# Ordering the routing scratch against the layernorm staging buffers that share the attention-output tensor

A Trainium2 kernel in raw Bass, reviewed for correctness before it was run.

## The reference

~~~python
import numpy as np
import jax
import jax.numpy as jnp
def _softmax(x, axis=-1):
    return jax.nn.softmax(x, axis=axis)
def _gelu(x):
    return jax.nn.gelu(x, approximate=True)
def _silu(x):
    return jax.nn.silu(x)
def _sigmoid(x):
    return jax.nn.sigmoid(x)
def _layernorm(x, axis=-1, eps=1e-05):
    m = jnp.mean(x, axis=axis, keepdims=True)
    v = jnp.var(x, axis=axis, keepdims=True)
    return (x - m) / jnp.sqrt(v + eps)
def _scatter_add(tgt, idx, src, axis=0):
    return tgt.at[idx].add(src)
def _segment_sum(src, seg, n):
    return jax.ops.segment_sum(src, seg, n)
kernel_name = 'mk_prb_d1_jaxref_r8_b8db9f'
def setup_inputs(seed: int=0):
    np.random.seed(seed)
    _w = jnp.asarray
    def _L0_attn_setup():
        import jax, jax.numpy as jnp
        import numpy as np
        WIDTH = 256
        NUM_HEADS = 16
        HEAD_DIM = WIDTH // NUM_HEADS
        ROPE_DIMS = HEAD_DIM // 2
        WINDOW = 64
        ROPE_BASE = 10000.0
        NEG_INF = -1000000000.0
        def apply_rope(x, dims, offset=0, base=ROPE_BASE):
            L = x.shape[2]
            half = dims // 2
            pos = (offset + jnp.arange(L)).astype(x.dtype)
            inv_freq = jnp.exp(-jnp.log(jnp.asarray(base, x.dtype)) * (jnp.arange(0, dims, 2).astype(x.dtype) / dims))
            theta = pos[:, None] * inv_freq[None, :]
            cos = jnp.cos(theta)[None, None]
            sin = jnp.sin(theta)[None, None]
            x1 = x[..., :half]
            x2 = x[..., half:dims]
            rest = x[..., dims:]
            rx1 = x1 * cos - x2 * sin
            rx2 = x1 * sin + x2 * cos
            return jnp.concatenate([rx1, rx2, rest], axis=-1)
        key = jax.random.key(seed)
        ks = jax.random.split(key, 6)
        B, L, D, hd = (2, 256, WIDTH, HEAD_DIM)
        x = jax.random.normal(ks[0], (B, L, D), dtype=jnp.float32)
        Wq = jax.random.normal(ks[1], (D, D), dtype=jnp.float32) * 0.02
        Wk = jax.random.normal(ks[2], (D, hd), dtype=jnp.float32) * 0.02
        Wv = jax.random.normal(ks[3], (D, hd), dtype=jnp.float32) * 0.02
        Wo = jax.random.normal(ks[4], (D, D), dtype=jnp.float32) * 0.02
        bo = jax.random.normal(ks[5], (D,), dtype=jnp.float32) * 0.02
        return {'x': x, 'Wq': Wq, 'Wk': Wk, 'Wv': Wv, 'Wo': Wo, 'bo': bo}
    _L0_attn_in = _L0_attn_setup()
    def _L0_ffn_setup():
        import jax, jax.numpy as jnp
        import numpy as np
        B, T, D = (2, 128, 256)
        E, F, K = (64, 64, 4)
        S, HS = (2, 64 * 4)
        key = jax.random.key(seed)
        ks = jax.random.split(key, 9)
        s = 0.02
        f32 = jnp.float32
        return {'x': jax.random.normal(ks[0], (B, T, D), f32), 'router_w': jax.random.normal(ks[1], (D, E), f32) * s, 'router_bias': jnp.zeros((E,), f32), 'wg': jax.random.normal(ks[2], (E, D, F), f32) * s, 'wu': jax.random.normal(ks[3], (E, D, F), f32) * s, 'wd': jax.random.normal(ks[4], (E, F, D), f32) * s, 'swg': jax.random.normal(ks[5], (S, D, HS), f32) * s, 'swu': jax.random.normal(ks[6], (S, D, HS), f32) * s, 'swd': jax.random.normal(ks[7], (S, HS, D), f32) * s}
    _L0_ffn_in = _L0_ffn_setup()
    _d = {'L0_attn_x': _L0_attn_in['x'], 'L0_attn_Wq': _L0_attn_in['Wq'], 'L0_attn_Wk': _L0_attn_in['Wk'], 'L0_attn_Wv': _L0_attn_in['Wv'], 'L0_attn_Wo': _L0_attn_in['Wo'], 'L0_attn_bo': _L0_attn_in['bo'], 'L0_ffn_router_w': _L0_ffn_in['router_w'], 'L0_ffn_router_bias': _L0_ffn_in['router_bias'], 'L0_ffn_wg': _L0_ffn_in['wg'], 'L0_ffn_wu': _L0_ffn_in['wu'], 'L0_ffn_wd': _L0_ffn_in['wd'], 'L0_ffn_swg': _L0_ffn_in['swg'], 'L0_ffn_swu': _L0_ffn_in['swu'], 'L0_ffn_swd': _L0_ffn_in['swd']}
    _x0 = _d['L0_attn_x']
    _d['L0_attn_x'] = jax.random.normal(jax.random.fold_in(jax.random.key(seed), 1), (4, 512, 256), dtype=_x0.dtype)
    del _x0
    return _d
def reference(L0_attn_x, L0_attn_Wq, L0_attn_Wk, L0_attn_Wv, L0_attn_Wo, L0_attn_bo, L0_ffn_router_w, L0_ffn_router_bias, L0_ffn_wg, L0_ffn_wu, L0_ffn_wd, L0_ffn_swg, L0_ffn_swu, L0_ffn_swd):
    def _L0_attn_ref(x, Wq, Wk, Wv, Wo, bo):
        import jax, jax.numpy as jnp
        import numpy as np
        WIDTH = 256
        NUM_HEADS = 16
        HEAD_DIM = WIDTH // NUM_HEADS
        ROPE_DIMS = HEAD_DIM // 2
        WINDOW = 64
        ROPE_BASE = 10000.0
        NEG_INF = -1000000000.0
        def apply_rope(x, dims, offset=0, base=ROPE_BASE):
            L = x.shape[2]
            half = dims // 2
            pos = (offset + jnp.arange(L)).astype(x.dtype)
            inv_freq = jnp.exp(-jnp.log(jnp.asarray(base, x.dtype)) * (jnp.arange(0, dims, 2).astype(x.dtype) / dims))
            theta = pos[:, None] * inv_freq[None, :]
            cos = jnp.cos(theta)[None, None]
            sin = jnp.sin(theta)[None, None]
            x1 = x[..., :half]
            x2 = x[..., half:dims]
            rest = x[..., dims:]
            rx1 = x1 * cos - x2 * sin
            rx2 = x1 * sin + x2 * cos
            return jnp.concatenate([rx1, rx2, rest], axis=-1)
        B, L, D = x.shape
        H, hd = (NUM_HEADS, HEAD_DIM)
        scale = hd ** (-0.5)
        q = (x @ Wq).reshape(B, L, H, hd).transpose(0, 2, 1, 3)
        k = (x @ Wk).reshape(B, L, 1, hd).transpose(0, 2, 1, 3)
        v = (x @ Wv).reshape(B, L, 1, hd).transpose(0, 2, 1, 3)
        q = apply_rope(q, ROPE_DIMS)
        k = apply_rope(k, ROPE_DIMS)
        i = jnp.arange(L)[:, None]
        j = jnp.arange(L)[None, :]
        allowed = (i - j >= 0) & (i - j < WINDOW)
        mask = jnp.where(allowed, 0.0, NEG_INF).astype(x.dtype)
        scores = jnp.einsum('bhqd,bkd->bhqk', q, k[:, 0]) * scale
        scores = scores + mask[None, None]
        attn = jax.nn.softmax(scores, axis=-1)
        out = jnp.einsum('bhqk,bkd->bhqd', attn, v[:, 0])
        out = out.transpose(0, 2, 1, 3).reshape(B, L, D)
        return out @ Wo + bo
    def _L0_ffn_ref(x, router_w, router_bias, wg, wu, wd, swg, swu, swd):
        import jax, jax.numpy as jnp
        import numpy as np
        B, T, D = (2, 128, 256)
        E, F, K = (64, 64, 4)
        S, HS = (2, 64 * 4)
        b, t, d = x.shape
        flat = x.reshape(b * t, d)
        n = flat.shape[0]
        logits = flat @ router_w
        scores = jax.nn.softmax(logits, axis=-1)
        _, topk_idx = jax.lax.top_k(logits + router_bias, K)
        topk_scores = jnp.take_along_axis(scores, topk_idx, axis=-1)
        topk_scores = topk_scores / topk_scores.sum(axis=-1, keepdims=True)
        comb = jnp.zeros((n, E), dtype=flat.dtype).at[jnp.arange(n)[:, None], topk_idx].set(topk_scores)
        g = jax.nn.silu(jnp.einsum('nd,edf->nef', flat, wg))
        u = jnp.einsum('nd,edf->nef', flat, wu)
        routed = jnp.einsum('ne,nef,efd->nd', comb, g * u, wd)
        sg = jax.nn.silu(jnp.einsum('nd,sdh->nsh', flat, swg))
        su = jnp.einsum('nd,sdh->nsh', flat, swu)
        shared = jnp.einsum('nsh,shd->nd', sg * su, swd)
        return (routed + shared).reshape(b, t, d)
    x = L0_attn_x
    xn = _layernorm(x, axis=-1)
    x = x + _L0_attn_ref(xn, L0_attn_Wq, L0_attn_Wk, L0_attn_Wv, L0_attn_Wo, L0_attn_bo) + _L0_ffn_ref(xn, L0_ffn_router_w, L0_ffn_router_bias, L0_ffn_wg, L0_ffn_wu, L0_ffn_wd, L0_ffn_swg, L0_ffn_swu, L0_ffn_swd)
    return x
_drawn_inputs = setup_inputs
def setup_inputs(seed=0):
    import zlib
    import numpy as np
    out = dict(_drawn_inputs(seed))
    spreads = {'L0_ffn_router_bias': (0.0, 0.8)}
    factors = {'L0_attn_Wq': 8.0,
     'L0_attn_Wk': 8.0,
     'L0_attn_Wv': 3.671,
     'L0_attn_Wo': 3.648,
     'L0_attn_bo': 45.002,
     'L0_ffn_router_w': 8.0,
     'L0_ffn_wg': 8.0,
     'L0_ffn_wu': 8.0,
     'L0_ffn_wd': 8.0,
     'L0_ffn_swg': 8.0,
     'L0_ffn_swu': 8.0,
     'L0_ffn_swd': 8.0}
    for name, (base, spread) in spreads.items():
        noise = np.random.default_rng([zlib.crc32(name.encode()), seed]).standard_normal(out[name].shape)
        drawn = base * np.exp(spread * noise) if base else spread * noise
        out[name] = jnp.asarray(drawn.astype(out[name].dtype))
    for name, factor in factors.items():
        out[name] = (out[name] * factor).astype(out[name].dtype)
    return out
~~~

## The kernel before

This version failed with a data race:

~~~text
RaceCondition: Single-core race (core 0)
WRITE(aT) without proper synchronization with prior op READ(aT) that updates s_xn0 to 32, but this WRITE only waited on s_xn0 >= 16. The prior op is SDMA packets on HWDGE queue of SP (qSPDynamicHW) engines 0,1,2,3,4,5,6,7,8,9,10,11,12,13,14,15 (#6 on engine 0).
Prior Instruction I-276 :  SP DMACopy wait:S[s_normed]>=12 out=[dt.float32@xn_d_set+262144:[[256, 128], [32768, 4], [1, 256]]] in=[dt.float32@aT_set+2048:[[4096, 128], [256, 4], [1, 256]]] queue=qSPDynamicHW mode=Copy oob_is_err=True cce_op=AluOpType.bypass single_packet=False ant_dge_precooked=True  update:S[s_xn0]+=16
Current Instruction I-610 : DVE TensorTensor out=[dt.float32@aT_set+2048:[[4096, 128], [1, 1024]]] in=[dt.bfloat16@wdn_set+6144:[[16384, 128], [1, 1024]], dt.float32@wdn_set+1024:[[8192, 128], [1, 1024]]] op=AluOpType.mult 
~~~

~~~python
from contextlib import ExitStack
import numpy as np
import concourse.bass as bass
from concourse import mybir
B, L, D = 4, 512, 256
H, HD = 16, 16
ROT = HD // 4
WINDOW = 64
ROPE_BASE = 10000.0
MASKED = -1.0e9
E, F, TOPK = 64, 64, 4
S, HS = 2, 256
P = 128
NT = B * L // P
TPB = L // P
NC = D // P
QB = P // WINDOW
NBLK = (NT * P * TOPK - E) // P + E
NQK = (H + 1) * HD
NPROJ = NQK + HD + E
FC = S * HS // P
SPLIT = 64
MAXROW = 3 * HD
EPS = 1e-5
def layout_constants():
    import ml_dtypes
    pos = np.arange(L, dtype=np.float32)
    inv = np.exp(-np.log(np.float32(ROPE_BASE)) * (np.arange(0, 2 * ROT, 2).astype(np.float32) / np.float32(2 * ROT))).astype(np.float32)
    theta = (pos[:, None] * inv[None, :]).astype(np.float32)
    part = np.arange(P)
    rows = lambda a: np.ascontiguousarray(a.reshape(TPB, P, ROT).transpose(1, 0, 2).reshape(P, TPB * ROT))
    f32 = {
        "ident": np.eye(P),
        "cos": rows(np.cos(theta)),
        "sin": rows(np.sin(theta)),
        "experts": np.tile(np.arange(E), (P, 1)),
        "token": part[:, None] + P * np.arange(NT)[None, :],
        "row": part[:, None],
        "half": (part // F)[:, None],
    }
    q, j = part % WINDOW, np.arange(P)
    band = (j[None, :] > q[:, None]) & (j[None, :] <= q[:, None] + WINDOW)
    first = band & (j[None, :] >= WINDOW)
    top = (part < WINDOW)[:, None]
    cost = lambda ok: np.where(ok, 0.0, MASKED)
    b16 = {
        "identb": np.eye(P),
        "mask": cost(band),
        "mask_first": cost(first),
        "maskT": np.where(top, cost(band), 0.0),
        "maskT_first": np.where(top, cost(first), 0.0),
        "spread": np.tile(np.where(top, np.eye(P)[:, :WINDOW], 0.0), (1, H // 2)),
        "before": (part[:, None] < part[None, :]),
        "ones": np.ones((P, P)),
        "ramp": np.tile(np.arange(P), (P, 1)),
    }
    pack = lambda d, t: ({n: (a.shape[1]) for n, a in d.items()}, np.concatenate([np.asarray(a, np.float32) for a in d.values()], 1).astype(t))
    return pack(f32, np.float32), pack(b16, ml_dtypes.bfloat16)
def build(nc, x, Wq, Wk, Wv, Wo, bo, router_w, router_bias, wg, wu, wd, swg, swu, swd, c32, c16, w32, w16, out):
    f32, f32r, bf16, f16 = mybir.dt.float32, mybir.dt.float32r, mybir.dt.bfloat16, mybir.dt.float16
    i32, u32 = mybir.dt.int32, mybir.dt.uint32
    ALU, ACT, AX = mybir.AluOpType, mybir.ActivationFunctionType, mybir.AxisListType
    pe, dve, act, pool, sp = nc.tensor, nc.vector, nc.scalar, nc.gpsimd, nc.sync
    ctx = ExitStack()
    sems, count, at, seen = {}, {}, {}, {}
    def did(ins, step, item=None, by=1):
        if step not in sems:
            sems[step], count[step] = ctx.enter_context(nc.semaphore("s_" + step)), 0
        ins.then_inc(sems[step], by)
        count[step] += by
        at[step, item] = count[step]
        return ins
    def need(eng, step, item=None):
        v = at[step, item]
        if seen.get((eng.engine, step), 0) < v:
            seen[eng.engine, step] = v
            eng.wait_ge(sems[step], v)
    def landed(ins, step, item=None):
        return did(ins, step, item, 16)
    def sb(name, shape, dt=f32):
        return ctx.enter_context(nc.sbuf_tensor(name, shape, dt))
    bank = [ctx.enter_context(nc.psum_tensor(f"bank{i}", [P, 512], f32)) for i in range(8)]
    cf, cb = sb("cf", [P, c32.shape[1]]), sb("cb", [P, c16.shape[1]], bf16)
    wproj = sb("wproj", [P, NC, NPROJ])
    wsh = sb("wsh", [P, NC, 2, S, HS])
    wshd = sb("wshd", [P, FC, D])
    wo_sb = sb("wo_sb", [P, NC, D])
    wgu = sb("wgu", [P, E * 2 * NC * F])
    wdn = sb("wdn", [P, E // 2 * D])
    xnT = sb("xnT", [P, NC, NT * P])
    aT = sb("aT", [P, NC * NT * P])
    qS = sb("qS", [P, 2, QB, H // 2, WINDOW], f32r)
    kS = sb("kS", [P, 2, WINDOW + L], f32r)
    bias_sb = sb("bias_sb", [P, E])
    pos_f, pos_i = sb("pos_f", [P, NT, TOPK]), sb("pos_i", [P, NT, TOPK], i32)
    gate = sb("gate", [P, NT, TOPK])
    slot_token = sb("slot_token", [P, P], i32)
    wslice = sb("wslice", [1, 2, P], i32)
    halfmask = sb("halfmask", [P, P])
    small = sb("small", [P, 1152])
    arena = sb("arena", [P, 10016])
    xn_d = nc.dram_tensor("xn_d", (NT * P, D), f32, kind="Internal").ap()
    y_d = nc.dram_tensor("y_d", (NBLK * P, D), f32, kind="Internal").ap()
    def columns(t, widths):
        r, o = {}, 0
        for n, w in widths.items():
            r[n] = t[:, o:o + w]
            o += w
        return r
    k32, k16 = columns(cf, w32), columns(cb, w16)
    ident = k32["ident"]
    class Region:
        def __init__(self, t):
            self.t, self.o = t, 0
        def take(self, n, dt=f32):
            words = n if dt in (f32, f32r, i32, u32) else n // 2
            v = self.t[:, self.o:self.o + words]
            self.o += words
            assert self.o <= self.t.shape[1], (self.o, self.t.shape)
            return v if dt == f32 else v.bitcast(dt)
    sm = Region(small)
    stats = sm.take(TPB * 6).rearrange("p (t s) -> p t s", s=6)
    mv = sm.take(NT * 2).rearrange("p (t s) -> p t s", s=2)
    var, rstd, newt = sm.take(NT), sm.take(NT), sm.take(NT)
    top8 = sm.take(NT * 8).rearrange("p (t k) -> p t k", k=8)
    arg8 = sm.take(NT * 8, u32).rearrange("p (t k) -> p t k", k=8)
    pick = sm.take(TOPK * NT).rearrange("p (k t) -> p k t", k=TOPK)
    nblk, ends, starts, cmp = sm.take(E), sm.take(E), sm.take(E), sm.take(E)
    blk_expert, tmp1 = sm.take(1), sm.take(4)
    slot_blk, slot_row = sm.take(NT * TOPK), sm.take(NT * TOPK)
    esum, emax = sm.take(NT), sm.take(NT)
    brow = sm.take(2 * P)
    x_b = x.rearrange("b (t p) d -> b p t d", p=P)
    xio = Region(aT)
    x_in = [xio.take(TPB * D).rearrange("p (t d) -> p t d", d=D) for _ in range(2)]
    x_n = [xio.take(TPB * D).rearrange("p (t d) -> p t d", d=D) for _ in range(2)]
    def load_x(b):
        if b >= 2:
            need(sp, "normed", (b - 2) * TPB + TPB - 1)
        landed(sp.dma_start(x_in[b % 2], x_b[b]), f"x{b % 2}", b)
    load_x(0)
    rows = lambda w: w.rearrange("(p c) n -> p c n", c=NC)
    landed(act.dma_start(cf[:, :], c32), "c32")
    load_x(1)
    col = 0
    for i, (w, n) in enumerate(((Wq, H * HD), (Wk, HD), (Wv, HD), (router_w, E))):
        landed(act.dma_start(wproj[:, :, col:col + n], rows(w)), "wproj", i)
        col += n
    landed(act.dma_start(cb[:, :], c16), "c16")
    landed(act.dma_start(bias_sb[:, :], router_bias.partition_broadcast(P)), "bias")
    ar = Region(arena)
    qk = ar.take(NT * NQK).rearrange("p (t h d) -> p t h d", h=H + 1, d=HD)
    rt = Region(wdn)
    logit = rt.take(NT * E).rearrange("p (t e) -> p t e", e=E)
    biased = rt.take(NT * E).rearrange("p (t e) -> p t e", e=E)
    v0 = ar.take(NT * 32).rearrange("p (t d) -> p t d", d=32)
    v1 = ar.take(NT * 32).rearrange("p (t d) -> p t d", d=32)
    did(pool.memset(v0[:, :, :], 1.0), "v_fill")
    did(pool.memset(v1[:, :, :], 1.0), "v_fill")
    need(pool, "v_fill")
    did(pool.memset(v1[0:WINDOW, :, 0:HD], 0.0), "v_fill")
    def normalize(b):
        need(dve, f"x{b % 2}", b)
        ts = slice(b * TPB, (b + 1) * TPB)
        for t in range(TPB):
            if b:
                need(dve, "moments", b * TPB + t - TPB)
            did(dve.bn_stats(stats[:, t, :], x_in[b % 2][:, t, :]), "stats", b * TPB + t)
        for t in range(TPB):
            need(dve, "stats", b * TPB + t)
            did(dve.bn_aggr(mv[:, b * TPB + t, :], stats[:, t, :]), "moments", b * TPB + t)
        need(dve, "moments", b * TPB + TPB - 1)
        did(dve.tensor_scalar(var[:, ts], mv[:, ts, 1], EPS, None, ALU.add), "var", b)
        need(act, "var", b)
        did(act.activation(newt[:, ts], var[:, ts], ACT.Sqrt), "root", b)
        need(dve, "root", b)
        did(dve.reciprocal(rstd[:, ts], newt[:, ts]), "rs", (b, 0))
        need(dve, "rs", (b, 0))
        did(dve.tensor_tensor(newt[:, ts], rstd[:, ts], rstd[:, ts], ALU.mult), "rs", (b, 1))
        need(dve, "rs", (b, 1))
        did(dve.tensor_tensor(newt[:, ts], newt[:, ts], var[:, ts], ALU.mult), "rs", (b, 2))
        need(dve, "rs", (b, 2))
        did(dve.tensor_scalar(newt[:, ts], newt[:, ts], -0.5, 1.5, ALU.mult, ALU.add), "rs", (b, 3))
        need(dve, "rs", (b, 3))
        did(dve.tensor_tensor(rstd[:, ts], rstd[:, ts], newt[:, ts], ALU.mult), "rs", (b, 4))
        need(dve, "rs", (b, 4))
        if b >= 2:
            need(dve, f"xn{b % 2}", b - 2)
            need(dve, "x_T", (b - 2) * TPB + TPB - 1)
        for t in range(TPB):
            T = b * TPB + t
            did(dve.tensor_scalar(x_n[b % 2][:, t, :], x_in[b % 2][:, t, :], mv[:, T, 0:1], rstd[:, T:T + 1],
                                  ALU.subtract, ALU.mult), "normed", T)
        need(sp, "normed", b * TPB + TPB - 1)
        landed(sp.dma_start(xn_d[b * L:(b + 1) * L, :].rearrange("(t p) d -> p t d", p=P), x_n[b % 2]),
               f"xn{b % 2}", b)
        if b + 2 < B:
            load_x(b + 2)
    def transpose_x(T):
        b, t = divmod(T, TPB)
        need(pe, "c32")
        need(pe, "normed", T)
        if T >= 2:
            need(pe, "xT_out", T - 2)
        for c in range(NC):
            ins = pe.transpose(bank[T % 2][:, c * P:(c + 1) * P], x_n[b % 2][:, t, c::NC], ident)
        did(ins, "x_T", T)
        need(act, "x_T", T)
        did(act.activation(xnT[:, :, T * P:(T + 1) * P], bank[T % 2][:, 0:D].rearrange("p (c n) -> p c n", c=NC),
                           ACT.Copy), "xT_out", T)
    def project(T):
        need(pe, "wproj", 3)
        need(pe, "xT_out", T)
        if T >= 2:
            need(pe, "proj_qk", T - 2)
            need(pe, "proj_v", T - 2)
        o = bank[2 + T % 2]
        for c in range(NC):
            ins = pe.matmul(o[:, 0:NPROJ], xnT[:, c, T * P:(T + 1) * P], wproj[:, c, :],
                            start=c == 0, stop=c == NC - 1)
        did(ins, "proj", T)
        need(act, "proj", T)
        did(act.activation(qk[:, T].rearrange("p h d -> p (h d)"), o[:, 0:NQK], ACT.Copy), "proj_qk", T)
        need(dve, "proj_qk", T)
        if T == 0:
            need(dve, "v_fill")
        did(dve.tensor_copy(logit[:, T, :], o[:, NQK + HD:NPROJ]), "logit", T)
        did(dve.tensor_copy(v0[:, T, 0:HD], o[:, NQK:NQK + HD]), "proj_v", T)
    for b in range(B):
        normalize(b)
        for T in range(b * TPB, (b + 1) * TPB):
            transpose_x(T)
            if T >= 1:
                project(T - 1)
    project(NT - 1)
    wgu_v = wgu[:, :].rearrange("p (e g c f) -> p e g c f", e=E, g=2, c=NC)
    EG = 16
    for i in range(E // EG):
        for g, w in enumerate((wg, wu)):
            for c in range(1):
                src = w[i * EG:(i + 1) * EG].rearrange("e (p c) f -> p e c f", c=NC)
                landed(sp.dma_start(wgu_v[:, i * EG:(i + 1) * EG, g], src), "wgu", (i, g))
    landed(sp.dma_start(wshd[:, :, :], swd.rearrange("s (k p) d -> p (s k) d", p=P)), "wshd")
    for gg in range(4):
        for e in range(2):
            for gh in range(2):
                r = gg * 64 + e * 32 + gh * 16
                h = 2 * (4 * gh + gg) + e
                landed(sp.dma_start(wo_sb[r % P:r % P + HD, r // P, :], Wo[h * HD:(h + 1) * HD, :]), "wo", r)
    onehot = rt.take(TOPK * NT * E, bf16).rearrange("p (k t e) -> p k t e", k=TOPK, e=E)
    member = rt.take(NT * E, bf16).rearrange("p (t e) -> p t e", e=E)
    earlier = rt.take((NT + 1) * E, bf16).rearrange("p (t e) -> p t e", e=E)
    expo = rt.take(NT * E).rearrange("p (t e) -> p t e", e=E)
    NR = 8
    who = [rt.take(P, f16) for _ in range(NR)]
    where = [rt.take(P, f16) for _ in range(NR)]
    product = aT[:, :].rearrange("p (k t e) -> p k t e", k=TOPK, e=E)
    rank = [bank[4][:, :].rearrange("p (t e) -> p t e", e=E), bank[5][:, :].rearrange("p (t e) -> p t e", e=E)]
    total = bank[6][:, 0:E]
    route_n = [0]
    def chain(ins):
        route_n[0] += 1
        did(ins, "route", route_n[0])
        need(dve, "route", route_n[0])
    over_tiles = lambda v: v.unsqueeze(1).to_broadcast([P, NT, E])
    need(dve, "bias")
    need(dve, "c32")
    need(dve, "c16")
    need(dve, "logit", NT - 1)
    chain(dve.tensor_tensor(biased, logit, over_tiles(bias_sb[:, :]), ALU.add))
    for t in range(NT):
        ins = dve.max(top8[:, t, :], biased[:, t, :])
    chain(ins)
    for t in range(NT):
        ins = dve.max_index(arg8[:, t, :], top8[:, t, :], biased[:, t, :])
    chain(ins)
    chain(dve.tensor_copy(pick, arg8[:, :, 0:TOPK].rearrange("p t k -> p k t")))
    for k in range(TOPK):
        ins = dve.tensor_tensor(onehot[:, k], over_tiles(k32["experts"]),
                                pick[:, k, :].unsqueeze(2).to_broadcast([P, NT, E]), ALU.is_equal)
    chain(ins)
    chain(dve.tensor_tensor(member, onehot[:, 0], onehot[:, 1], ALU.add))
    chain(dve.tensor_tensor(member, member, onehot[:, 2], ALU.add))
    chain(dve.tensor_tensor(member, member, onehot[:, 3], ALU.add))
    chain(dve.memset(earlier[:, 0, :], 0.0))
    for t in range(NT):
        chain(dve.tensor_tensor(earlier[:, t + 1, :], earlier[:, t, :], member[:, t, :], ALU.add))
    at["earlier", None], sems["earlier"] = at["route", route_n[0]], sems["route"]
    need(pe, "c16")
    need(pe, "earlier")
    for t in range(NT):
        o = rank[t // 8][:, t % 8, :]
        pe.matmul(o, k16["before"], member[:, t, :], start=True, stop=False)
        pe.matmul(o, k16["ones"], earlier[:, t, :], start=False, stop=True)
    did(pe.matmul(total, k16["ones"], earlier[:, NT, :], start=True, stop=True), "ranked")
    MAGIC = float(1.5 * 2 ** 23)
    need(dve, "ranked")
    chain(dve.tensor_scalar(nblk, total, 1.0 / P, 0.5 - 1.0 / (2 * P), ALU.mult, ALU.add))
    chain(dve.tensor_scalar(nblk, nblk, MAGIC, None, ALU.add))
    chain(dve.tensor_scalar(nblk, nblk, MAGIC, None, ALU.subtract))
    chain(dve.memset(cmp, 1.0))
    chain(dve.tensor_tensor_scan(ends, cmp, nblk, 0.0, ALU.mult, ALU.add))
    chain(dve.tensor_tensor(starts, ends, nblk, ALU.subtract))
    chain(dve.tensor_scalar(starts, starts, float(P), None, ALU.mult))
    for i in range(2):
        ins = dve.tensor_tensor(biased[:, 8 * i:8 * i + 8, :], rank[i],
                                starts.unsqueeze(1).to_broadcast([P, 8, E]), ALU.add)
    chain(ins)
    for k in range(TOPK):
        ins = dve.tensor_tensor(product[:, k], onehot[:, k], biased, ALU.mult)
    chain(ins)
    chain(dve.tensor_reduce(pos_f[:, :, :].rearrange("p t k -> p k t"), product, AX.X, ALU.add))
    flat_pos = pos_f[:, :, :].rearrange("p t k -> p (t k)")
    chain(dve.tensor_scalar(slot_blk, flat_pos, 1.0 / P, -(0.5 - 1.0 / (2 * P)), ALU.mult, ALU.add))
    chain(dve.tensor_scalar(slot_blk, slot_blk, MAGIC, None, ALU.add))
    chain(dve.tensor_scalar(slot_blk, slot_blk, MAGIC, None, ALU.subtract))
    chain(dve.scalar_tensor_tensor(slot_row, slot_blk, -float(P), flat_pos, ALU.mult, ALU.add))
    table = bank[7][:, 0:P]
    for i in range(NT * TOPK):
        if i >= NR:
            need(dve, "tabled", i - NR)
        dve.tensor_scalar(where[i % NR], k16["ramp"], slot_row[:, i:i + 1], None, ALU.is_equal)
        did(dve.tensor_scalar(who[i % NR], k16["ramp"], slot_blk[:, i:i + 1],
                              k32["token"][:, i // TOPK:i // TOPK + 1], ALU.is_equal, ALU.mult), "onehots", i)
        need(pe, "onehots", i)
        did(pe.matmul(table, where[i % NR], who[i % NR], start=i == 0, stop=i == NT * TOPK - 1), "tabled", i)
    did(dve.tensor_scalar(cmp, ends, k32["row"], None, ALU.is_le), "blk_cmp")
    need(dve, "blk_cmp")
    chain(dve.tensor_reduce(blk_expert, cmp, AX.X, ALU.add))
    chain(dve.tensor_scalar(blk_expert, blk_expert, float(E - 1), None, ALU.min))
    at["blk_expert", None], sems["blk_expert"] = at["route", route_n[0]], sems["route"]
    need(dve, "tabled", NT * TOPK - 1)
    chain(dve.tensor_copy(slot_token[:, :], table))
    did(dve.tensor_copy(pos_i[:, :, :], pos_f[:, :, :]), "slots")
    diag = brow[:, 0:P]
    chain(dve.tensor_scalar(diag, ident, blk_expert, None, ALU.mult))
    onesf = brow[:, P:2 * P]
    chain(dve.memset(onesf, 1.0))
    at["diag", None], sems["diag"] = at["route", route_n[0]], sems["route"]
    need(pe, "diag")
    expert_row = bank[6][:, P:2 * P]
    did(pe.matmul(expert_row, onesf, diag, start=True, stop=True), "expert_row")
    need(dve, "expert_row")
    chain(dve.tensor_scalar(diag, expert_row, float(E // 2), None, ALU.is_ge))
    chain(dve.tensor_scalar(halfmask[:, :], diag, k32["half"], None, ALU.is_equal))
    chain(dve.scalar_tensor_tensor(onesf, diag, -float(E // 2), expert_row, ALU.mult, ALU.add))
    chain(dve.tensor_scalar(wslice[0:1, 0, :], expert_row[0:1, :], 2.0 * NC * F, None, ALU.mult))
    did(dve.tensor_scalar(wslice[0:1, 1, :], onesf[0:1, :], float(D), None, ALU.mult), "wslice")
    chain(dve.tensor_reduce(emax, logit, AX.X, ALU.max))
    did(dve.tensor_tensor(expo, logit, emax.unsqueeze(2).to_broadcast([P, NT, E]), ALU.subtract), "shifted")
    need(act, "shifted")
    did(act.activation(expo, expo, ACT.Exp), "expo")
    need(dve, "expo")
    chain(dve.tensor_reduce(esum, expo, AX.X, ALU.add))
    chain(dve.reciprocal(esum, esum))
    for k in range(TOPK):
        ins = dve.tensor_tensor(product[:, k], onehot[:, k], expo, ALU.mult)
    chain(ins)
    chain(dve.tensor_reduce(gate[:, :, :].rearrange("p t k -> p k t"), product, AX.X, ALU.add))
    over_k = lambda v: v.unsqueeze(2).to_broadcast([P, NT, TOPK])
    chain(dve.tensor_tensor(gate[:, :, :], gate[:, :, :], over_k(esum), ALU.mult))
    chain(dve.tensor_reduce(emax, gate[:, :, :], AX.X, ALU.add))
    chain(dve.reciprocal(emax, emax))
    did(dve.tensor_tensor(gate[:, :, :], gate[:, :, :], over_k(emax), ALU.mult), "gate")
    wdn_v = wdn[:, :].rearrange("p (j d) -> p j d", d=D)
    need(sp, "gate")
    for h in range(2):
        landed(sp.dma_start(wdn_v[h * F:(h + 1) * F], wd[h * E // 2:(h + 1) * E // 2].rearrange("j f d -> f j d")),
               "wdn", h)
    qtok = [ar.take(H * SPLIT).rearrange("p (h c) -> p h c", c=SPLIT) for _ in range(2)]
    ktok = [ar.take(2 * SPLIT).rearrange("p (e c) -> p e c", c=SPLIT) for _ in range(2)]
    later = Region(wsh[:, :, :, :, :].rearrange("p c g s h -> p (c g s h)"))
    probs = [later.take(H * WINDOW) for _ in range(2)]
    oT = ar.take(4 * P).rearrange("p (g n) -> p g n", g=4)
    a_tok = ar.take(D)
    rope = [ar.take((H + 1) * ROT).rearrange("p (h d) -> p h d", d=ROT) for _ in range(4)]
    negmax = [ar.take(H) for _ in range(2)]
    negmaxT = [ar.take(P) for _ in range(2)]
    rden = ar.take(H)
    k_scaled = ar.take(HD)
    for i in range(2):
        did(pool.memset(qtok[i][:, :, :], 0.0), "fill", ("q", i))
        did(pool.memset(ktok[i][:, :, :], 0.0), "fill", ("k", i))
        did(pool.memset(kS[:, i, 0:WINDOW].bitcast(u32), 0), "fill", ("kS", i))
    need(pool, "fill", ("kS", 1))
    for i in range(2):
        did(pool.memset(ktok[i][:, :, MAXROW:MAXROW + 1], 1.0), "fill", ("one", i))
    pool_n = [0]
    def pchain(ins):
        pool_n[0] += 1
        did(ins, "prep", pool_n[0])
        need(pool, "prep", pool_n[0])
    def rotate(T):
        t = T % TPB
        need(pool, "c32")
        need(pool, "proj_qk", T)
        x1, x2 = qk[:, T, :, 0:ROT], qk[:, T, :, ROT:2 * ROT]
        cs = k32["cos"][:, t * ROT:(t + 1) * ROT].unsqueeze(1).to_broadcast([P, H + 1, ROT])
        sn = k32["sin"][:, t * ROT:(t + 1) * ROT].unsqueeze(1).to_broadcast([P, H + 1, ROT])
        pool.tensor_tensor(rope[0], x1, cs, ALU.mult)
        pool.tensor_tensor(rope[1], x2, sn, ALU.mult)
        pool.tensor_tensor(rope[2], x1, sn, ALU.mult)
        pchain(pool.tensor_tensor(rope[3], x2, cs, ALU.mult))
        pool.tensor_tensor(x1, rope[0], rope[1], ALU.subtract)
        pchain(pool.tensor_tensor(x2, rope[2], rope[3], ALU.add))
        q, k = qk[:, T, 0:H, :], qk[:, T, H, :]
        qt, kt = qtok[T % 2], ktok[T % 2]
        if T >= 2:
            need(pool, "qk_T", T - 2)
        pchain(pool.tensor_scalar(k_scaled, k, HD ** -0.5, None, ALU.mult))
        pool.tensor_copy(qt[:, :, 0:HD].bitcast(f32r), q)
        pchain(pool.tensor_copy(kt[:, :, 0:HD].bitcast(f32r), k_scaled.unsqueeze(1).to_broadcast([P, 2, HD])))
        pool.tensor_copy(qt[:, :, HD:2 * HD], qt[:, :, 0:HD])
        pool.tensor_copy(kt[:, :, 2 * HD:3 * HD], kt[:, :, 0:HD])
        pool.tensor_tensor(qt[:, :, 2 * HD:3 * HD], q, qt[:, :, 0:HD], ALU.subtract)
        did(pool.tensor_tensor(kt[:, :, HD:2 * HD], k_scaled.unsqueeze(1).to_broadcast([P, 2, HD]),
                               kt[:, :, 0:HD], ALU.subtract), "rotated", T)
    def shift_v(b):
        ts = slice(b * TPB, (b + 1) * TPB)
        need(sp, "proj_v", b * TPB + TPB - 1)
        need(sp, "v_fill")
        landed(sp.dma_start(v1[WINDOW:P, ts, 0:HD], v0[0:WINDOW, ts, 0:HD]), "v1", (b, 0))
        landed(sp.dma_start(v1[0:WINDOW, b * TPB + 1:(b + 1) * TPB, 0:HD],
                            v0[WINDOW:P, b * TPB:(b + 1) * TPB - 1, 0:HD]), "v1", (b, 1))
    last7 = [None]
    def bank7(eng_need=True):
        if last7[0]:
            need(pe, *last7[0])
    def stack(T):
        b, t = divmod(T, TPB)
        need(pe, "rotated", T)
        for i in range(2):
            o = bank[4 + i]
            if T >= 1:
                need(pe, "q_out", (T - 1, i))
            elif i == 0:
                need(pe, "slots")
            for g in range(4):
                ins = pe.transpose(o[:, g * P:(g + 1) * P],
                                   qtok[T % 2][:, 2 * (4 * i + g):2 * (4 * i + g) + 2, :].rearrange("p h c -> p (h c)"), ident)
            did(ins, "q_T", (T, i))
        bank7()
        did(pe.transpose(bank[7][:, 0:P], ktok[T % 2].rearrange("p e c -> p (e c)"), ident), "qk_T", T)
        for i in range(2):
            need(act, "q_T", (T, i))
            if T >= 2:
                need(act, "by_key", (T - 2, QB - 1))
            did(act.activation(qS[:, T % 2, :, 4 * i:4 * i + 4, :],
                               bank[4 + i][:, :].rearrange("p (g s q) -> p s g q", g=4, s=QB), ACT.Copy), "q_out", (T, i))
        need(dve, "qk_T", T)
        if t == 0 and b >= 2:
            need(dve, "by_key", ((b - 1) * TPB - 1, QB - 1))
        did(dve.tensor_copy(kS[:, b % 2, WINDOW + t * P:WINDOW + (t + 1) * P], bank[7][:, 0:P]), "k_out", T)
        last7[0] = ("k_out", T)
    def maxima(T, s):
        b, t = divmod(T, TPB)
        w = t * P + s * WINDOW
        need(pe, "k_out", T)
        need(pe, "q_out", (T, 1))
        need(pe, "c16")
        if (T, s) != (0, 0):
            need(pe, "max", (T, s - 1) if s else (T - 1, QB - 1))
        m = k16["mask_first" if t == 0 and s == 0 else "mask"].unsqueeze(1).to_broadcast([P, 4, P])
        for e in range(2):
            pe.matmul(bank[e][:, :].rearrange("p (g n) -> p g n", g=4), k16["identb"], m, start=True, stop=False, skip_group_check=True)
        for e in range(2):
            r = slice(SPLIT * e, SPLIT * e + MAXROW)
            for g in range(4):
                ins = pe.matmul(bank[e][:, g * P:(g + 1) * P],
                                qS[r, T % 2, s, 2 * g:2 * g + 2, :].rearrange("p g q -> p (g q)"),
                                kS[r, b % 2, w:w + P], start=False, stop=True, skip_group_check=True)
            did(ins, "by_query", (T, s, e))
        if s == 0 and T >= 2:
            need(dve, "max_T", T - 2)
        for e in range(2):
            need(dve, "by_query", (T, s, e))
            did(dve.tensor_reduce(negmax[T % 2][:, s * 8 + 4 * e:s * 8 + 4 * e + 4],
                                  bank[e][:, :].rearrange("p (g n) -> p g n", g=4), AX.X, ALU.max, negate=True),
                "max", (T, s) if e else (T, s, 0))
    def place_maxima(T):
        need(pe, "max", (T, QB - 1))
        bank7()
        did(pe.transpose(bank[7][0:H, 0:P], negmax[T % 2], ident), "max_T", T)
        need(dve, "max_T", T)
        if T >= 2:
            for i in range(4):
                need(dve, "placed", (T - 2, i))
        did(dve.tensor_copy(negmaxT[T % 2][0:H, :], bank[7][0:H, 0:P]), "max_out", T)
        last7[0] = ("max_out", T)
        need(sp, "max_out", T)
        need(sp, "q_out", (T, 1))
        for s in range(QB):
            for e in range(2):
                src = negmaxT[T % 2][s * 8 + 4 * e:s * 8 + 4 * e + 4, :]
                dst = qS[SPLIT * e + MAXROW:SPLIT * e + MAXROW + 1, T % 2, s, :, :].bitcast(f32)
                landed(sp.dma_start(dst, src.rearrange("g (i q) -> g i q", i=2)), "placed", (T, 2 * s + e))
    def scores(T, s):
        b, t = divmod(T, TPB)
        n, w = QB * T + s, t * P + s * WINDOW
        for i in range(4):
            need(pe, "placed", (T, i))
        if n >= 1:
            need(pe, "exp", n - 1)
        m = k16["maskT_first" if t == 0 and s == 0 else "maskT"]
        for e in range(2):
            pe.matmul(bank[2 + e][:, :], m, k16["spread"], start=True, stop=False)
        for e in range(2):
            r = slice(SPLIT * e, SPLIT * e + MAXROW + 1)
            ins = pe.matmul(bank[2 + e][:, :].rearrange("p (g q) -> p g q", g=8), kS[r, b % 2, w:w + P],
                            qS[r, T % 2, s, :, :], start=False, stop=True)
            did(ins, "by_key", (T, s) if e else (T, s, 0))
        if n >= 2:
            need(act, "weighted", n - 2)
        for e in range(2):
            need(act, "by_key", (T, s) if e else (T, s, 0))
            did(act.activation(probs[n % 2][:, e * 512:(e + 1) * 512], bank[2 + e][:, :], ACT.Exp), "exp",
                n if e else (n, 0))
    def weigh(T, s):
        n = QB * T + s
        need(pe, "exp", n)
        if s == 1:
            v = v0[:, T, :]
        else:
            v = v1[:, T, :]
            need(pe, "v1", (T // TPB, 1))
        if s == 0 and T:
            need(pe, "o_out", T - 1)
        for j in range(4):
            ins = pe.matmul(bank[6][32 * j:32 * j + 32, s * 256:(s + 1) * 256], v,
                            probs[n % 2][:, j * 256:(j + 1) * 256], start=True, stop=True)
        did(ins, "weighted", n)
    def finish_attention(T):
        need(act, "weighted", QB * T + 1)
        if T:
            need(act, "o_T", T - 1)
        did(act.activation(oT.rearrange("p g (s q) -> p s g q", s=QB),
                           bank[6][:, :].rearrange("p (s g q) -> p s g q", s=QB, g=4), ACT.Copy), "o_out", T)
        need(pe, "o_out", T)
        bank7()
        for g in range(4):
            ins = pe.transpose(bank[7][:, g * P:(g + 1) * P], oT[:, g, :], ident)
        did(ins, "o_T", T)
        need(dve, "o_T", T)
        o = bank[7][:, :].rearrange("p (j c) -> p j c", c=2 * HD)
        if T:
            need(dve, "a_T", T - 1)
        did(dve.reciprocal(rden.unsqueeze(2), o[:, :, HD:HD + 1]), "rden", T)
        need(dve, "rden", T)
        did(dve.tensor_tensor(a_tok.rearrange("p (j c) -> p j c", c=HD), o[:, :, 0:HD],
                              rden.unsqueeze(2).to_broadcast([P, H, HD]), ALU.mult), "a_tok", T)
        last7[0] = ("a_tok", T)
        need(pe, "a_tok", T)
        for c in range(NC):
            ins = pe.transpose(bank[7][:, c * P:(c + 1) * P], a_tok[:, c * P:(c + 1) * P], ident)
        did(ins, "a_T", T)
        need(act, "a_T", T)
        if T == 0:
            need(act, "gate")
        did(act.activation(aT[:, :].rearrange("p (c n) -> p c n", c=NC)[:, :, T * P:(T + 1) * P],
                           bank[7][:, 0:D].rearrange("p (c n) -> p c n", c=NC), ACT.Copy), "aT", T)
        last7[0] = ("aT", T)
    for b in range(B):
        shift_v(b)
    need(pe, "expert_row")
    last7[0] = ("slots", None)
    rotate(0)
    rotate(1)
    for T in range(NT + 1):
        if T < NT:
            stack(T)
            if T + 2 < NT:
                rotate(T + 2)
            maxima(T, 0)
        if T:
            scores(T - 1, 0)
        if T < NT:
            maxima(T, 1)
        if T:
            weigh(T - 1, 0)
            scores(T - 1, 1)
        if T < NT:
            place_maxima(T)
        if T:
            weigh(T - 1, 1)
            finish_attention(T - 1)
    need(sp, "weighted", QB * NT - 1)
    for g, w in enumerate((swg, swu)):
        for s in range(S):
            landed(sp.dma_start(wsh[:, :, g, s, :], rows(w[s])), "wsh", (g, s))
    rg = Region(arena)
    NX = 6
    xg = [rg.take(D) for _ in range(NX)]
    xgT = [rg.take(D) for _ in range(2)]
    sg = [rg.take(F) for _ in range(2)]
    hh = [rg.take(2 * F).rearrange("p (i f) -> p i f", i=2) for _ in range(2)]
    hT = [rg.take(P) for _ in range(2)]
    NY = 3
    yb = [rg.take(D) for _ in range(NY)]
    def gather(i):
        if i == 0:
            need(pool, "a_tok", NT - 1)
            need(pool, "route", route_n[0])
            for b in (B - 2, B - 1):
                need(pool, f"xn{b % 2}", b)
        if i >= NX:
            need(pool, "g_T", i - NX)
        landed(pool.indirect_dma_start(out=xg[i % NX], out_offset=None, in_=xn_d,
                                       in_offset=bass.IndirectOffsetOnAxis(ap=slot_token[:, i:i + 1], axis=0)),
               f"gather{i % NX}", i)
    def turn(i):
        need(pe, f"gather{i % NX}", i)
        if i >= 2:
            need(pe, "gT_out", i - 2)
        elif i == 0:
            need(pe, "aT", NT - 1)
            need(pe, "max", (NT - 1, QB - 1))
        for c in range(NC):
            ins = pe.transpose(bank[i % 2][:, c * P:(c + 1) * P], xg[i % NX][:, c::NC], ident)
        did(ins, "g_T", i)
        need(dve, "g_T", i)
        if i >= 2:
            need(dve, "up", i - 2)
        did(dve.tensor_copy(xgT[i % 2], bank[i % 2][:, 0:D]), "gT_out", i)
    def up(i):
        if i == 0:
            need(pe, "wslice")
            need(pe, "exp", QB * NT - 1)
            for j in range(E // EG):
                for g in range(2):
                    need(pe, "wgu", (j, g))
        need(pe, "gT_out", i)
        if i >= 2:
            need(pe, "h", i - 2)
        with pe.register(f"up{i}") as r:
            pe.reg_load(r, wslice[0:1, 0, i:i + 1])
            o = pe.snap(r, min_val=0, max_val=(E - 1) * 2 * NC * F)
            w = wgu[:, bass.ds(o, 2 * NC * F)].rearrange("p (g c f) -> p g c f", g=2, c=NC)
            for c in range(NC):
                ins = pe.matmul(bank[2 + i % 2][:, 0:2 * F].rearrange("p (g f) -> p g f", g=2),
                                xgT[i % 2][:, c * P:(c + 1) * P], w[:, :, c, :], start=c == 0, stop=c == NC - 1)
        did(ins, "up", i)
        need(act, "up", i)
        if i >= 2:
            need(act, "h", i - 2)
        did(act.activation(sg[i % 2], bank[2 + i % 2][:, 0:F], ACT.Silu), "silu", i)
        need(dve, "silu", i)
        if i >= 2:
            need(dve, "h_T", i - 2)
        did(dve.tensor_tensor(hh[i % 2], bank[2 + i % 2][:, F:2 * F].unsqueeze(1).to_broadcast([P, 2, F]),
                              sg[i % 2].unsqueeze(1).to_broadcast([P, 2, F]), ALU.mult), "h", i)
    def turn_h(i):
        need(pe, "h", i)
        if i >= 2:
            need(pe, "hT_out", i - 2)
        did(pe.transpose(bank[4 + i % 2][:, 0:P], hh[i % 2].rearrange("p i f -> p (i f)"), ident), "h_T", i)
        need(act, "h_T", i)
        if i >= 2:
            need(act, "down", i - 2)
        did(act.activation(hT[i % 2], bank[4 + i % 2][:, 0:P], ACT.Copy, scale=halfmask[:, i:i + 1]), "hT_out", i)
    def down(i):
        if i == 0:
            need(pe, "wdn", 1)
        need(pe, "hT_out", i)
        if i >= 2:
            need(pe, "y_out", i - 2)
        with pe.register(f"down{i}") as r:
            pe.reg_load(r, wslice[0:1, 1, i:i + 1])
            o = pe.snap(r, min_val=0, max_val=(E // 2 - 1) * D)
            ins = pe.matmul(bank[6 + i % 2][:, 0:D], hT[i % 2], wdn[:, bass.ds(o, D)], start=True, stop=True)
        did(ins, "down", i)
        eng = act if i % 2 else dve
        need(eng, "down", i)
        if i >= NY:
            need(eng, f"y{i % NY}", i - NY)
        if i % 2:
            did(act.activation(yb[i % NY], bank[6 + i % 2][:, 0:D], ACT.Copy), "y_out1", i)
        else:
            did(dve.tensor_copy(yb[i % NY], bank[6 + i % 2][:, 0:D]), "y_out0", i)
        at["y_out", i] = at[f"y_out{i % 2}", i]
        need(sp, f"y_out{i % 2}", i)
        landed(sp.dma_start(y_d[i * P:(i + 1) * P, :], yb[i % NY]), f"y{i % NY}", i)
    base_need = need
    def need(eng, step, item=None):
        if step == "y_out":
            step = f"y_out{item % 2}"
        base_need(eng, step, item)
    for i in range(NBLK):
        gather(i)
        if i >= 0:
            turn(i)
        if i >= 1:
            up(i - 1)
        if i >= 2:
            turn_h(i - 2)
        if i >= 3:
            down(i - 3)
    up(NBLK - 1)
    turn_h(NBLK - 2)
    down(NBLK - 3)
    turn_h(NBLK - 1)
    down(NBLK - 2)
    down(NBLK - 1)
    sgl = [rg.take(512) for _ in range(2)]
    hs = rg.take(FC * L).rearrange("p (k n) -> p k n", k=FC)
    yk = [rg.take(TOPK * D).rearrange("p (k d) -> p k d", k=TOPK) for _ in range(2)]
    xr = [rg.take(D) for _ in range(2)]
    acc = [rg.take(D) for _ in range(2)]
    bo_sb = rg.take(D)
    x_t = x.rearrange("b (t p) d -> (b t) p d", p=P)
    out_t = out.rearrange("b (t p) d -> (b t) p d", p=P)
    need(act, "a_tok", NT - 1)
    landed(act.dma_start(bo_sb, bo.partition_broadcast(P)), "bo")
    def shared_up(b):
        for k in range(FC):
            n = b * FC + k
            s, f0 = divmod(k * P, HS)
            for g in range(2):
                o = bank[2 * g + n % 2]
                if n >= 2:
                    need(pe, "hs", n - 2)
                elif n == 0:
                    need(pe, "wsh", (1, 1))
                    need(pe, "h", NBLK - 1)
                    need(pe, "gT_out", NBLK - 1)
                for c in range(NC):
                    ins = pe.matmul(o[:, :], wsh[:, c, g, s, f0:f0 + P], xnT[:, c, b * L:(b + 1) * L],
                                    start=c == 0, stop=c == NC - 1)
            did(ins, "shared", n)
            need(act, "shared", n)
            if n >= 2:
                need(act, "hs", n - 2)
            did(act.activation(sgl[n % 2], bank[n % 2][:, :], ACT.Silu), "sgl", n)
            need(dve, "sgl", n)
            if b and k == 0:
                need(dve, "projected", b * TPB - 1)
            did(dve.tensor_tensor(hs[:, k, :], sgl[n % 2], bank[2 + n % 2][:, :], ALU.mult), "hs", n)
    def fetch(T):
        if T == 0:
            for i in range(NY):
                need(pool, f"y{(NBLK - 1 - i) % NY}", NBLK - 1 - i)
            need(pool, "slots")
        if T >= 2:
            need(pool, "summed", T - 2)
        for k in range(TOPK):
            landed(pool.indirect_dma_start(out=yk[T % 2][:, k, :], out_offset=None, in_=y_d,
                                           in_offset=bass.IndirectOffsetOnAxis(ap=pos_i[:, T, k:k + 1], axis=0)),
                   f"yk{T % 2}", (T, k))
        if T >= 2:
            need(sp, "summed", T - 2)
        elif T == 0:
            need(sp, "a_tok", NT - 1)
        landed(sp.dma_start(xr[T % 2], x_t[T]), f"xr{T % 2}", T)
    def project_out(T):
        t = T % TPB
        o = bank[4 + T % 2]
        if T == 0:
            for r in (240,):
                need(pe, "wo", r)
            need(pe, "wshd")
        if T >= 2:
            need(pe, "summed0", T - 2)
        elif T == 0:
            need(pe, "hT_out", NBLK - 1)
        need(pe, "hs", (T // TPB) * FC + FC - 1)
        aTv = aT[:, :].rearrange("p (c n) -> p c n", c=NC)
        for c in range(NC):
            pe.matmul(o[:, 0:D], aTv[:, c, T * P:(T + 1) * P], wo_sb[:, c, :], start=c == 0, stop=False)
        for k in range(FC):
            ins = pe.matmul(o[:, 0:D], hs[:, k, t * P:(t + 1) * P], wshd[:, k, :], start=False, stop=k == FC - 1)
        did(ins, "projected", T)
    def total_up(T):
        a = acc[T % 2]
        need(dve, "projected", T)
        if T == 0:
            need(dve, "bo")
            need(dve, "gate")
        if T >= 2:
            need(dve, f"out{T % 2}", T - 2)
        did(dve.tensor_tensor(a, bank[4 + T % 2][:, 0:D], bo_sb, ALU.add), "summed0", T)
        need(dve, "summed0", T)
        need(dve, f"xr{T % 2}", T)
        did(dve.tensor_tensor(a, a, xr[T % 2], ALU.add), "sum", (T, -1))
        need(dve, "sum", (T, -1))
        for k in range(TOPK):
            need(dve, f"yk{T % 2}", (T, TOPK - 1))
            did(dve.scalar_tensor_tensor(a, yk[T % 2][:, k, :], gate[:, T, k:k + 1], a, ALU.mult, ALU.add),
                "sum" if k < TOPK - 1 else "summed", (T, k) if k < TOPK - 1 else T)
            if k < TOPK - 1:
                need(dve, "sum", (T, k))
        need(sp, "summed", T)
        landed(sp.dma_start(out_t[T], a), f"out{T % 2}", T)
    shared_up(0)
    fetch(0)
    fetch(1)
    for T in range(NT):
        project_out(T)
        if T % TPB == TPB - 1 and T + 1 < NT:
            shared_up(T // TPB + 1)
        total_up(T)
        if T + 2 < NT:
            fetch(T + 2)
    for T in (NT - 2, NT - 1):
        need(sp, f"out{T % 2}", T)
    ctx.close()
_INS = ["x", "Wq", "Wk", "Wv", "Wo", "bo", "router_w", "router_bias", "wg", "wu", "wd", "swg", "swu", "swd"]
def kernel(**inputs):
    import concourse.bacc as bacc
    from concourse.bass_utils import run_bass_kernel_spmd
    nc = bacc.Bacc("TRN2", target_bir_lowering=False, num_devices=1)
    (w32, c32), (w16, c16) = layout_constants()
    arrays = {f"in_{n}": np.ascontiguousarray(inputs[("L0_attn_" if n in ("x", "Wq", "Wk", "Wv", "Wo", "bo") else "L0_ffn_") + n])
              for n in _INS}
    arrays["const32"], arrays["const16"] = c32, c16
    args = [nc.dram_tensor(n, a.shape, mybir.dt.from_np(a.dtype), kind="ExternalInput").ap() for n, a in arrays.items()]
    out = nc.dram_tensor("out_0", (B, L, D), mybir.dt.float32, kind="ExternalOutput").ap()
    build(nc, *args, w32, w16, out)
    r = run_bass_kernel_spmd(nc, [arrays], core_ids=[0])
    return r.results[0]["out_0"]
~~~

## The change

The tensor `aT` serves three times: as staging for `x_in` and `x_n`, as the routing scratch `product`, and finally as the transposed attention output. Before VectorE first writes `product`, the change makes it wait until the last two stores of normalized rows to `xn_d` have landed and the last PE transpose of `x_n` has finished. The later users of `aT` inherit that order through the existing `gate` step.

~~~diff
--- before.py
+++ after.py
@@ -305,8 +305,11 @@
     for i in range(2):
         ins = dve.tensor_tensor(biased[:, 8 * i:8 * i + 8, :], rank[i],
                                 starts.unsqueeze(1).to_broadcast([P, 8, E]), ALU.add)
     chain(ins)
+    for b in (B - 2, B - 1):
+        need(dve, f"xn{b % 2}", b)
+    need(dve, "x_T", NT - 1)
     for k in range(TOPK):
         ins = dve.tensor_tensor(product[:, k], onehot[:, k], biased, ALU.mult)
     chain(ins)
     chain(dve.tensor_reduce(pos_f[:, :, :].rearrange("p t k -> p k t"), product, AX.X, ALU.add))
~~~

## The check

The check is the build for the chip, then a run in the instruction-level simulator with its race detector on. The run must end, and the outputs must be finite and agree with the reference within bounds. The ways it can end:

A. it passes
B. a data race: two accesses to the same memory (SBUF, PSUM or DRAM) that nothing orders, a PSUM bank conflict among them
C. a semaphore race: a wait that different increments can meet, or an increment or clear that is not ordered with a wait and can change what the wait sees
D. deadlock or hang: instructions wait on each other for ever, whether the build finds the cycle, the simulator stops, or the run times out
E. NaN or inf turns up in an output or on the way
F. wrong values: finite, but they differ from the reference by more than the check allows
G. a read of memory that was never written or still holds another tile's data, or an access out of bounds
H. the build refuses the kernel: no space, an operand or instruction that the hardware rules do not allow, or a check of the builder such as low-precision accumulation
I. the chip stops the program with an error

## The review, before the run

**The changed waits, with numbers.** `x_in` occupies words 0..2047 of `aT`, and `x_n[0]` and `x_n[1]` occupy 2048..3071 and 3072..4095. `product[:, k]` covers 1024 words, so k=0,1 fall on `x_in` and k=2,3 on `x_n`.
- The reported conflict was k=2 against the b=2 store.
- `s_xn0` gets 16 at b=0 and 32 at b=2; `s_xn1` gets 16 at b=1 and 32 at b=3. The new `need(dve, f"xn{b % 2}", b)` waits for 32 on both.
- The b store is issued only after VectorE waited for b-2, so neither 32 can be reached by a mixture of transfers.
- `need(dve, "x_T", NT - 1)` waits for 16, which covers the PE reads.
- `x_in` is read only by VectorE, and its loads were awaited.
- The waited-for work is emitted earlier and does not depend on routing, so no cycle arises.

**Later users of `aT`.** The second `product` write follows the chained `pos_f` reduction. ScalarE's first `aT` write has `need(act, "gate")`, which follows both reductions and the new waits. PE reads after `need(pe, "aT", NT - 1)`.

**`wdn` as routing scratch.** 7200 of 8192 words are used. `need(sp, "gate")` precedes the weight load. By then VectorE has waited on `ranked`, on `tabled` 63 (the `where`/`who` reads) and on `expo`.

**`wsh` as `probs`.** 2 x 1024 words fill it exactly. The reload waits on `weighted` 31, and PE then waits for all four loads.

**Arena reuse.** The attention layout ends at word 9040 and the expert layout at 9856, of 10016.
- `xg` through `yb` (0..3455) fall on `qk`. Pool's last read is behind `rotated` 15, which reaches `a_tok` 15.
- `hs` (4480..6527) falls on `v0`, `v1` and `qtok`. VectorE's `o_T` 15 wait covers the `weighted` reads, and PE had waited for `v1` 128.
- `yk[1]` (7552..8575) falls on `oT` and `a_tok`. PE's `a_T` 15 precedes turn(0), hence every `y` store that `fetch(0)` waits for.
- `xr` falls on `negmax`, `negmaxT` and `rden`. `need(sp, "a_tok", NT - 1)` comes after `placed` 15.
- `acc` and `bo_sb` start beyond word 9040.

**PSUM.** ScalarE and VectorE do not read one bank together: `logit` waits for `proj_qk`, and `h` waits for `silu`. `last7` serializes bank 7. Bank 6's `expert_row` read is chained before any attention maximum. Entry to the expert phase waits on `max`, `exp`, `o_out` and `aT`; the shared phase waits on `gT_out`, `h` and `hT_out` of block 126.

**Rings.** `gather` (6), `y` (3), `yk`, `xr` and `out` each have one semaphore per slot. A slot is reissued only after its consumer finished. `hs` waits for `projected` before it is overwritten.

**Hang.** Every `need` names a step already emitted, so emission order is a valid execution order. ScalarE and VectorE increment separate `y_out0` and `y_out1`.

**Least trust: several transfers in flight on one semaphore.**
- `shift_v` issues eight DMAs on `s_v1`, and PE waits for 32 before batch 0. The Trainium skill's DMA page says such a wait can be filled by a later transfer's early engine completions. The race message, however, ascribes one target value to each transfer ("updates s_xn0 to 32"), and by that measure 32 covers the first two.
- `placed` waits at 16, 32, 48, 64, and `wgu` waits up to 128. Both end at the full total, so their data is safe. Only a strict rule about intermediate waits would object.
- No such wait ran before the earlier failure, so that run is no evidence either way.

**Numerics and initialization.** `qtok`, `ktok`, the `kS` pad and `v0`/`v1` are filled. Rounding by `MAGIC` gives the right block counts at remainders 0, 1 and 127. Tokens up to 2047 are exact in fp16. The hi/lo split protects the scores, and an error in the inserted maximum cancels in the normalization. Head order in `wo_sb` matches `a_tok`. A near-tie in top-4 is a small risk.

**Build.** The earlier version built, and only waits were added.

Chances: A 69%, B 12%, C 9%, D 1%, E 2%, F 5%, G 1%, H 0.5%, I 0.5%.

Forecast: A

## The result

The version failed with a semaphore race.

~~~text
SemaphoreRace: PE (I-1182) waits for semaphore $148 s_placed >= 16, which can be met by SP (I-1124) (incremented it to 16) and also by SP (I-1127) (incremented it to 64): on hardware the wait may pass after either.
~~~

## The repair

A later version passed the same check. Against the failing version:

~~~diff
--- before.py
+++ after.py
@@ -422,9 +422,9 @@
         ts = slice(b * TPB, (b + 1) * TPB)
         need(sp, "proj_v", b * TPB + TPB - 1)
         need(sp, "v_fill")
-        landed(sp.dma_start(v1[WINDOW:P, ts, 0:HD], v0[0:WINDOW, ts, 0:HD]), "v1", (b, 0))
+        landed(sp.dma_start(v1[WINDOW:P, ts, 0:HD], v0[0:WINDOW, ts, 0:HD]), f"v1_{b}")
         landed(sp.dma_start(v1[0:WINDOW, b * TPB + 1:(b + 1) * TPB, 0:HD],
-                            v0[WINDOW:P, b * TPB:(b + 1) * TPB - 1, 0:HD]), "v1", (b, 1))
+                            v0[WINDOW:P, b * TPB:(b + 1) * TPB - 1, 0:HD]), f"v1_{b}")
     last7 = [None]
     def bank7(eng_need=True):
         if last7[0]:
@@ -486,8 +486,7 @@
         did(pe.transpose(bank[7][0:H, 0:P], negmax[T % 2], ident), "max_T", T)
         need(dve, "max_T", T)
         if T >= 2:
-            for i in range(4):
-                need(dve, "placed", (T - 2, i))
+            need(dve, f"placed{T % 2}", T - 2)
         did(dve.tensor_copy(negmaxT[T % 2][0:H, :], bank[7][0:H, 0:P]), "max_out", T)
         last7[0] = ("max_out", T)
         need(sp, "max_out", T)
@@ -496,12 +495,11 @@
             for e in range(2):
                 src = negmaxT[T % 2][s * 8 + 4 * e:s * 8 + 4 * e + 4, :]
                 dst = qS[SPLIT * e + MAXROW:SPLIT * e + MAXROW + 1, T % 2, s, :, :].bitcast(f32)
-                landed(sp.dma_start(dst, src.rearrange("g (i q) -> g i q", i=2)), "placed", (T, 2 * s + e))
+                landed(sp.dma_start(dst, src.rearrange("g (i q) -> g i q", i=2)), f"placed{T % 2}", T)
     def scores(T, s):
         b, t = divmod(T, TPB)
         n, w = QB * T + s, t * P + s * WINDOW
-        for i in range(4):
-            need(pe, "placed", (T, i))
+        need(pe, f"placed{T % 2}", T)
         if n >= 1:
             need(pe, "exp", n - 1)
         m = k16["maskT_first" if t == 0 and s == 0 else "maskT"]
@@ -525,7 +523,7 @@
             v = v0[:, T, :]
         else:
             v = v1[:, T, :]
-            need(pe, "v1", (T // TPB, 1))
+            need(pe, f"v1_{T // TPB}")
         if s == 0 and T:
             need(pe, "o_out", T - 1)
         for j in range(4):
@@ -628,9 +626,7 @@
         if i == 0:
             need(pe, "wslice")
             need(pe, "exp", QB * NT - 1)
-            for j in range(E // EG):
-                for g in range(2):
-                    need(pe, "wgu", (j, g))
+            need(pe, "wgu", (E // EG - 1, 1))
         need(pe, "gT_out", i)
         if i >= 2:
             need(pe, "h", i - 2)
~~~

## Which parts matter

Each of these was run through the same check:

- only the part of the repair at lines 631 to 633 (from `for j in range(E // EG):`) of the failing version: failed with a semaphore race, as before
- the repair without its part at lines 631 to 633 (from `for j in range(E // EG):`) of the failing version: failed with a semaphore race ("SemaphoreRace: PE (I-3032) waits for semaphore $121 s_wgu >= 32, which can be met by SP (I-444) (incremented it to 32) and also by SP (I-450) (incremented it to 128): on hardware the wait may pass after either.")

## Why

**The fault.** `place_maxima` starts four DMAs from SP back to back, all on one semaphore: `landed(sp.dma_start(dst, src.rearrange("g (i q) -> g i q", i=2)), "placed", (T, 2 * s + e))`. SP waits for `max_out` and `q_out` before the first of them and for nothing between them. For T=0 they are recorded as raising `s_placed` to 16, 32, 48 and 64.

`scores` then waits once per transfer: `for i in range(4):` with `need(pe, "placed", (T, i))`. `need` emits a `wait_ge` for every value PE has not yet waited for. The first call, `scores(0, 0)`, therefore emits waits for 16, 32, 48 and 64.

The wait for 16 was meant to say "the first transfer has landed". All four transfers may be in flight when PE reaches it, so a later one can supply the increments. The message says this: `s_placed >= 16` can be met by I-1124, which brought the count to 16, and by I-1127, which brought it to 64. These are the first and the last of the four T=0 transfers.

**Why it appears now.** The `aT` waits in the change have nothing to do with it. The `placed` lines are the same in the version before, whose run stopped at I-610, ahead of this wait. With that data race gone, the run reaches I-1182.

**The repair.** Each engine that waits for a group of transfers now waits for it once, at the group's total. `scores` has `need(pe, f"placed{T % 2}", T)`. All four transfers share the key T, so the recorded value is the last one: 64 for T=0 on `placed0`. The VectorE loop over `(T - 2, i)` becomes one wait in the same way. Only all four transfers together can bring the count there.

Two semaphores by parity also keep the transfers of T-1 off the semaphore on which VectorE waits for T-2. The next user of the same semaphore, T, starts only after VectorE's `max_out`, which follows that wait.

The `wgu` part is the same fault: eight loads on one semaphore and eight PE waits from 16 to 128. It becomes `need(pe, "wgu", (E // EG - 1, 1))`, the total of 128.

**What the part runs decide.** The `wgu` part alone still failed with a semaphore race, as before. The repair without it failed on `s_wgu >= 32`, which I-444 (to 32) or I-450 (to 128) can meet. So the `wgu` part is necessary but not sufficient, and something in the rest is needed too. The message points to the `placed` lines.

**The `v1` lines.** `shift_v` puts eight DMAs on `s_v1`, up to 128, and PE waits for 32 at batch 0. That total covers two transfers while six more may be in flight. The repair gives each batch its own semaphore, `f"v1_{b}"`, whose total is 32. No run tried this part apart from the others. The same rule suggests that the check would reject the old lines, but this is not run.

**Cure or silence.** For `placed` and `wgu` the last wait was already the full total and preceded the reads, so the repair removes ambiguous waits rather than a wrong read. For `v1` the first wait fell short of the total that could be in flight, and the repair closes that gap in the ordering.

**Not settled.** No run shows whether one `placed` semaphore with a single wait per T would pass. Nor is it shown why the `wgu` message names 32 rather than 16.

## On a chip

The reported wait should do no harm: PE goes on to wait for all 64 before `scores` reads the rows of `qS` that these transfers write, and the transfers of the next T start only after PE has passed that total, so by the code only the checker objects there. The `v1` wait for 32 is different: the Trainium skill's page "DMA: Bandwidth & Descriptors" says early engine completions of later DMAs on a shared semaphore can fill such a wait, so PE could read `v1` before batch 0 has landed; this is not run on a chip.

## The review in hindsight

The review named the cause under "Least trust" but forecast a pass. What went wrong is the weight given to this: "Both end at the full total, so their data is safe. Only a strict rule about intermediate waits would object." Both sentences hold, but ending C in the list, "a wait that different increments can meet", is that strict rule; the review gave it 9%, having just cited the page that says such waits can be met by other transfers.

It discounted this with "The race message, however, ascribes one target value to each transfer". That message reported two unordered accesses to `aT`. It says which value a transfer brings the count to, and nothing about which increments may satisfy a lower wait. The review's "by that measure 32 covers the first two" was thus a guess about the checker; on the hardware, by the page it cited, 32 on `s_v1` does not cover them.

The code decides the matter. Four `"placed"` transfers leave SP with no wait between them, and PE's first wait is for 16 out of a coming 64. The "Rings" paragraph notes one semaphore per slot; `placed`, `v1` and `wgu` each put several unseparated transfers on one semaphore, and PE first waits there for less than their total.

It was right that the earlier run, which ended before these waits, was no evidence for them.

## What to carry to other kernels

When several DMAs in flight share one semaphore and the later ones are started without a wait for the earlier ones, wait only for the total of all that can have been started so; a wait for an intermediate value can be met by a later transfer, even if a wait for the total follows. If a consumer needs only some of them, give that group its own semaphore. When a change removes the failure that stopped a run, check afresh every wait beyond that point, since the earlier run never tested them.
